# A change to a kernel

A Trainium2 kernel in Tile. Each change is traced through the code before it is run; then its result is given, and at the end why.

## The inputs

The reference program's inputs, by name, type and shape:

~~~text
x: float32 [8, 100, 512]
ctx_1024: float32 [8, 722, 512]
mask_BxS2_bk0: bool [8, 722]
L0_ffn_gate: float32 [512, 16]
L0_ffn_W1: float32 [16, 512, 1024]
L0_ffn_b1: float32 [16, 1024]
L0_ffn_W2: float32 [16, 1024, 512]
L0_ffn_b2: float32 [16, 512]
L1_xattn_ln_x_g: float32 [512]
L1_xattn_ln_x_b: float32 [512]
L1_xattn_ln_l_g: float32 [512]
L1_xattn_ln_l_b: float32 [512]
L1_xattn_q_gamma: float32 [64]
L1_xattn_k_gamma: float32 [64]
L1_xattn_W_q: float32 [512, 512]
L1_xattn_W_kv: float32 [512, 1024]
L1_xattn_W_out: float32 [512, 512]
L1_xattn_b_out: float32 [512]
L1_ffn_Wg: float32 [4, 512]
L1_ffn_bg: float32 [4]
L1_ffn_Wi: float32 [2048, 512]
L1_ffn_Wo: float32 [512, 2048]
L1_ffn_A: float32 [4, 4, 512]
L1_ffn_B: float32 [4, 2048, 4]
~~~

## The kernel

This version passes the check below. Parts that the changes do not touch are left out, as marked.

~~~python
from contextlib import ExitStack
import concourse.bass as bass
import concourse.tile as tile
from concourse import mybir
from concourse.bass import ds
from concourse.masks import make_identity
from concourse._compat import with_exitstack
F32 = mybir.dt.float32
U8 = mybir.dt.uint8
I32 = mybir.dt.int32
AF = mybir.ActivationFunctionType
ALU = mybir.AluOpType
AX = mybir.AxisListType
PSUM = bass.MemoryType.PSUM
P = 128
B, S, D = 8, 100, 512
S2 = 722
NTOK = B * S
NT = 7
NPAD = NT * P
DC = D // P
NE, HID = 16, 1024
HC = HID // P
TOPK = 3
CAPS = (256, 224) + (192,) * 5 + (160,) * 5 + (128,) * 4
BASES = tuple(sum(CAPS[:s]) for s in range(NE))
NROW, CMAX = sum(CAPS), CAPS[0]
NH, DH = 8, 64
NPAIR = NH // 2
KEYS = S2 + S
MW = (S2 + 3) // 4
KG = ((0, 4), (4, 7))
FE, FF, FTOPK = 4, 2048, 2
FC = FF // P
EPS = 1e-5
BIG = 1e30
FMAX = 3.4028234663852886e38
RC = 6
RLAST = S2 - (RC - 1) * P
KP, KC = 128, 7
KLAST = KEYS - (KC - 1) * KP
NCH, CW = 15, 49
LANES = NCH + 1
LAG = NCH - 1
NSTEP = S + LAG
GW = CW * (NCH + 1)
PIECES = (0, 17, 34, 51, 68, 85, 102, NSTEP)
JC = 4
def rows_of(c):
    return P if c < RC - 1 else RLAST
def key_rows(c):
    return KP if c < KC - 1 else KLAST
def tok_rows(t):
    return P if t < NT - 1 else NTOK - (NT - 1) * P
# ... lines 55 to 81 left out
):
    nc = tc.nc
    const = ctx.enter_context(tc.tile_pool(name="const", bufs=1))
    state = ctx.enter_context(tc.tile_pool(name="state", bufs=1))
    small = ctx.enter_context(tc.tile_pool(name="small", bufs=4))
    dist_d = tc.dram_tile([B, NSTEP + LANES - 1, GW], F32, name="dist_d")
    step_d = tc.dram_tile([NSTEP + LANES * B, B * GW], F32, name="step_d")
# ... lines 89 to 92 left out
    ident = const.tile([P, P], F32, name="ident")
    make_identity(nc, ident)
    ones = const.tile([P, P], F32, name="ones")
    nc.gpsimd.memset(ones, 1.0)
    lncol = const.tile([P, 4, DC], F32, name="lncol")
    nc.sync.dma_start(out=lncol, in_=ln_cols)
    gcol = const.tile([P, 2], F32, name="gcol")
    nc.sync.dma_start(out=gcol, in_=gamma_cols)
    qgs = const.tile([P, 1], F32, name="qgs")
    nc.vector.tensor_scalar_mul(qgs, gcol[:, 0:1], DH ** -0.5)
    X = state.tile([P, NT, D], F32, name="X")
# ... lines 104 to 107 left out
    def row_stats(rows, cnt, pool, tag):
        mv = pool.tile([P, cnt, 2], F32, tag=f"mv{tag}", name=f"mv{tag}")
        if any(r.shape[0] < P for r in rows):
            nc.gpsimd.memset(mv, 1.0)
        for i, r in enumerate(rows):
            n = r.shape[0]
            st = pool.tile([P, 6], F32, tag=f"st{tag}", name=f"st{tag}")
            nc.vector.bn_stats(st[:n], r)
            nc.vector.bn_aggr(mv[:n, i, :], st[:n])
        rstd = pool.tile([P, cnt], F32, tag=f"rs{tag}", name=f"rs{tag}")
# ... lines 118 to 120 left out
        shift = pool.tile([P, cnt], F32, tag=f"sh{tag}", name=f"sh{tag}")
        nc.vector.scalar_tensor_tensor(shift, mv[:, :, 0], -1.0, rstd, ALU.mult, ALU.mult)
        return rstd, shift
    def token_norm(work, psum, dst, scale=None, again=False):
        rstd, shift = row_stats([X[:, t, :] for t in range(NT)], NT, small, "t")
        if again:
            z = work.tile([P, NT, D], F32, tag="z", name="z", bufs=1)
            for t in range(NT):
                nc.scalar.activation(
                    z[:, t, :], X[:, t, :], AF.Identity, bias=shift[:, t : t + 1], scale=rstd[:, t : t + 1]
                )
            src = z
            rstd, shift = row_stats([z[:, t, :] for t in range(NT)], NT, small, "t")
        else:
            src = X
        for t in range(NT):
            xh = work.tile([P, D], F32, tag="xh", name="xh")
            nc.vector.tensor_scalar(
                xh, src[:, t, :], rstd[:, t : t + 1], shift[:, t : t + 1], ALU.mult, ALU.add
            )
            pt = psum.tile([P, D], F32, tag="mm", name="pt")
            for dc in range(DC):
                nc.tensor.transpose(pt[:, dc * P : (dc + 1) * P], xh[:, dc * P : (dc + 1) * P], ident)
            ptv = pt.rearrange("p (c n) -> p c n", c=DC)
            cols = ds(t * P, P)
            if again:
                for dc in range(DC):
                    nc.scalar.activation(
                        dst[:, dc, cols], ptv[:, dc, :], AF.Identity,
                        bias=lncol[:, 3, dc : dc + 1], scale=lncol[:, 2, dc : dc + 1],
                    )
            elif scale is None:
                nc.scalar.copy(dst[:, :, cols], ptv)
            else:
                nc.scalar.mul(dst[:, :, cols], ptv, scale)
    def softmax_rows(lg, ne, pool):
        mx = pool.tile([P, NT], F32, tag="smx", name="smx")
        nc.vector.tensor_reduce(mx, lg, AX.X, ALU.max)
        nc.vector.tensor_tensor(lg, lg, mx.unsqueeze(2).to_broadcast([P, NT, ne]), ALU.subtract)
        nc.scalar.activation(lg, lg, AF.Exp)
        sm = pool.tile([P, NT], F32, tag="ssm", name="ssm")
        nc.vector.tensor_reduce(sm, lg, AX.X, ALU.add)
        nc.vector.reciprocal(sm, sm)
        nc.vector.tensor_tensor(lg, lg, sm.unsqueeze(2).to_broadcast([P, NT, ne]), ALU.mult)
    def keep_topk(sc, ne, k, pool):
        tri = pool.tile([P, ne, ne], F32, tag="tri", name="tri")
# ... lines 167 to 173 left out
        ahead = pool.tile([P, NT, ne, ne], F32, tag="ahead", name="ahead")
        same = pool.tile([P, NT, ne, ne], F32, tag="same", name="same")
# ... lines 176 to 179 left out
        rank = pool.tile([P, NT, ne], F32, tag="rank", name="rank")
        nc.vector.tensor_reduce(rank, ahead, AX.X, ALU.add)
        nc.vector.scalar_tensor_tensor(sc, rank, float(k) - 0.5, sc, ALU.is_lt, ALU.mult)
    kv_scope = ctx.enter_context(ExitStack())
    kvw = kv_scope.enter_context(tc.tile_pool(name="kvw", bufs=1, side="right"))
    kps = kv_scope.enter_context(tc.tile_pool(name="kvpsum", bufs=4, space=PSUM, side="right"))
    wc = kvw.tile([P, DC, 2 * D], F32, name="wc")
    kbias = kvw.tile([P, D], F32, name="kbias")
    crstd = kvw.tile([P, B, RC], F32, name="crstd")
    far = const.tile([P, GW], F32, name="far")
    nc.gpsimd.memset(far, BIG)
    for r0, r1 in ((0, LAG), (LAG + S, NSTEP + LANES - 1)):
        nc.sync.dma_start(
            out=dist_d[:, r0:r1, :].rearrange("b r w -> r b w"), in_=far[: r1 - r0].unsqueeze(1).to_broadcast([r1 - r0, B, GW])
        )
    wave = ctx.enter_context(ExitStack())
    wv = wave.enter_context(tc.tile_pool(name="wave", bufs=1))
    dist = wv.tile([P, NSTEP, CW], F32, name="dist")
    C = wv.tile([P, NSTEP + 1, CW + 1], F32, name="C")
    with tc.tile_pool(name="dwork", bufs=2, side="right") as dw, tc.tile_pool(name="dpsum", bufs=4, space=PSUM) as dps:
        xm2 = dw.tile([P, DC, NPAD], F32, name="xm2", bufs=1)
        token_norm(dw, dps, xm2, scale=-2.0)
        pb = dps.tile([P, D], F32, tag="mm", name="pb")
        for dc in range(DC):
            xsq = dw.tile([P, NTOK], F32, tag="xsq", name="xsq")
# ... lines 205 to 210 left out
        bb = dw.tile([S, B], F32, name="bb", bufs=1)
        nc.vector.tensor_copy(bb, pb[:S, :B])
        dds = [dw.tile([S, GW], F32, name=f"dd{i}", bufs=1) for i in range(2)]
        for dd in dds:
            nc.gpsimd.memset(dd, BIG)
        def skewed(b):
            nc.scalar.dma_start(
                out=dist[b * LANES : (b + 1) * LANES],
                in_=bass.AP(
                    dist_d.tensor, dist_d.offset + b * (NSTEP + LANES - 1) * GW + NCH * CW,
                    [[GW - CW, LANES], [GW, NSTEP], [1, CW]],
                ),
            )
        for b in range(B):
            ct = dw.tile([P, DC, S2], F32, tag="ct", name="ct", bufs=4)
            nc.sync.dma_start(out=ct, in_=context_t[b].rearrange("(c p) i -> p c i", p=P))
            csq = dw.tile([P, DC, S2], F32, tag="csq", name="csq")
# ... lines 228 to 230 left out
            pd = [dps.tile([P, D], F32, tag="mm", name="pd") for _ in range(2)]
# ... lines 232 to 246 left out
            nc.scalar.dma_start(out=dist_d[b, LAG : LAG + S, :], in_=dd)
            if b > 0:
                skewed(b - 1)
        skewed(B - 1)
    zero = const.tile([P, D], F32, name="zero")
# ... lines 252 to 257 left out
    kvp = kv_scope.enter_context(tc.tile_pool(name="kv", bufs=2, side="right"))
    path = state.tile([B, S + 1], F32, name="path")
    vbias = state.tile([P, D], F32, name="vbias")
    vcol = state.tile([P, DC], F32, name="vcol")
    with tc.tile_pool(name="align", bufs=2) as al:
        two_i = al.tile([P, CW], F32, name="two_i", bufs=1)
        nc.gpsimd.iota(two_i, pattern=[[2, CW]], base=0, channel_multiplier=0, allow_small_or_imprecise_dtypes=True)
        two_i1 = al.tile([B, S2], F32, name="two_i1", bufs=1)
        nc.gpsimd.iota(two_i1, pattern=[[2, S2]], base=1, channel_multiplier=0, allow_small_or_imprecise_dtypes=True)
        lane = al.tile([P, B, LANES], F32, name="lane", bufs=1)
# ... lines 268 to 272 left out
        base = al.tile([P, 3], F32, name="base", bufs=1)
# ... lines 274 to 283 left out
        inner = al.tile([P, PIECES[1], CW], F32, name="inner", bufs=1)
        nc.gpsimd.memset(inner, 1.0)
        nc.gpsimd.memset(inner[:, :, 0:1], 0.0)
        def codes(s0, s1):
            sh = [P, s1 - s0, CW]
            up, diag, left = C[:, s0 + 1 : s1 + 1, 0:CW], C[:, s0:s1, 0:CW], C[:, s0:s1, 1 : CW + 1]
            u = al.tile(sh, F32, tag="u", name="u")
            v = al.tile(sh, F32, tag="v", name="v", bufs=1)
# ... lines 292 to 301 left out
        def over(k):
            return [i - i % LANES + min(i % LANES + k, LANES - 1) for i in range(32)]
        piece = 0
        for s in range(NSTEP):
            nc.vector.stream_shuffle(C[:, s + 1, 0:1], C[:, s, CW : CW + 1], over(1))
            best = al.tile([P, CW], F32, tag="best", name="best")
# ... lines 308 to 314 left out
        LEAD = LANES // 2
        last = al.tile([P, 2, LEAD + NSTEP], F32, name="last", bufs=1)
        moved = al.tile([P, LEAD + NSTEP], F32, name="moved", bufs=1)
# ... lines 318 to 328 left out
        for s0, s1 in zip(PIECES[-2::-1], PIECES[:0:-1]):
            F = C[:, s0 + 1 : s1 + 1, :]
# ... lines 331 to 335 left out
            nc.sync.dma_start(
                out=bass.AP(
                    step_d.tensor, step_d.offset + s0 * B * GW + B * GW - CW,
                    [[B * GW - CW, P], [B * GW, s1 - s0], [1, CW]],
                ),
                in_=dist[:, s0:s1, :],
            )
        nc.gpsimd.memset(path[:, S : S + 1], float(2 * (S2 - 1) + 1))
        third = al.tile([B, JC, S2], F32, name="third", bufs=1)
        rows = [t.rearrange("p s i -> p (s i)")[:B, : JC * S2].rearrange("p (j i) -> p j i", j=JC) for t in (C, dist)]
        rows.append(third)
        for n, j in enumerate(range(S - JC, -1, -JC)):
            scol = rows[(n + 2) % 3]
            nc.sync.dma_start(
                out=scol,
                in_=bass.AP(
                    step_d.tensor, step_d.offset + (LAG + j) * B * GW + (B - 1) * GW + CW,
                    [[LANES * B * GW - GW, B], [B * GW, JC], [1, S2]],
                ),
            )
            for i in range(JC - 1, -1, -1):
                junk = al.tile([B, S2], F32, tag="junk", name="junk", bufs=1)
                nc.vector.scalar_tensor_tensor(
                    junk, two_i1, path[:, j + i + 1 : j + i + 2], scol[:, i, :], ALU.is_le, ALU.mult,
                    accum_out=path[:, j + i : j + i + 1],
                )
    wave.close()
    with tc.tile_pool(name="sums", bufs=2) as sp, tc.tile_pool(name="spsum", bufs=4, space=PSUM) as sps:
        sel = sp.tile([B, B, P], F32, name="sel", bufs=1)
        nc.vector.tensor_copy(sel, ident[:B, :B].unsqueeze(2).to_broadcast([B, B, P]))
        pf = [sps.tile([P, D], F32, tag="mm", name="pf") for _ in range(2)]
# ... lines 367 to 372 left out
        fb = sp.tile([P, B, S + 1], F32, name="fb", bufs=1)
# ... lines 374 to 378 left out
        key = sp.tile([P, RC], F32, name="key", bufs=1)
# ... lines 380 to 382 left out
        on = sp.tile([P, RC, B, S], F32, name="on", bufs=1)
        for c in range(RC):
            below = sp.tile([P, B, S], F32, tag="below", name="below", bufs=1)
# ... lines 386 to 389 left out
        E = sp.tile([P, NT, D], F32, name="E", bufs=1)
        for b in range(B):
            cr = sp.tile([P, RC, D], F32, tag="cr2", name="cr2", bufs=3)
# ... lines 393 to 396 left out
            pe = sps.tile([P, D], F32, tag="mm", name="pe")
# ... lines 398 to 400 left out
            er = sp.tile([S, D], F32, tag="er", name="er")
# ... lines 402 to 411 left out
    xpool = ctx.enter_context(tc.tile_pool(name="xpool", bufs=1))
    xT = xpool.tile([P, DC, NPAD], F32, name="xT")
    def ranks(sc, ne, pool):
        other = sc.unsqueeze(2).to_broadcast([P, NT, ne, ne])
        own = sc.unsqueeze(3).to_broadcast([P, NT, ne, ne])
        ahead = pool.tile([P, NT, ne, ne], F32, tag="ahead", name="ahead")
        same = pool.tile([P, NT, ne, ne], F32, tag="same", name="same")
        nc.vector.tensor_tensor(ahead, other, own, ALU.is_gt)
        nc.vector.tensor_tensor(same, other, own, ALU.is_equal)
        nc.vector.tensor_tensor(same, same, tri.unsqueeze(1).to_broadcast([P, NT, ne, ne]), ALU.mult)
        nc.vector.tensor_tensor(ahead, ahead, same, ALU.add)
        rank = pool.tile([P, NT, ne], F32, tag="rank", name="rank")
        nc.vector.tensor_reduce(rank, ahead, AX.X, ALU.add)
        return rank
    halves = ((0, 4), (4, NT))
    with tc.tile_pool(name="moeg", bufs=1) as mg:
        xh = mg.tile([P, NT, D], F32, name="xh")
        b2r = mg.tile([NE, D], F32, name="b2r")
        nc.sync.dma_start(out=b2r, in_=b2)
        g = mg.tile([P, NT, NE], F32, name="g")
        gov = mg.tile([P, NT, NE], F32, name="gov")
        gk = mg.tile([P, NT, TOPK], F32, name="gk")
        seen = mg.tile([P, NT, TOPK], I32, name="seen")
        order = mg.tile([P, NE], I32, name="order")
        spill = mg.tile([P, 1], I32, name="spill")
        with tc.tile_pool(name="route", bufs=1) as mr, tc.tile_pool(name="rpsum", bufs=2, space=PSUM) as rps:
            wgate = mr.tile([P, DC, NE], F32, name="wgate")
            nc.sync.dma_start(out=wgate, in_=gate.rearrange("(c p) e -> p c e", p=P))
            tri = mr.tile([P, NE, NE], F32, name="tri")
# ... lines 441 to 445 left out
            before = mr.tile([P, P], F32, name="before")
# ... lines 447 to 451 left out
            real = mr.tile([P, NT], F32, name="real")
# ... lines 453 to 457 left out
            num = mr.tile([P, NE], F32, name="num")
            nc.gpsimd.iota(num, pattern=[[1, NE]], base=0, channel_multiplier=0, allow_small_or_imprecise_dtypes=True)
            spare = mr.tile([P, NT, TOPK], F32, name="spare")
# ... lines 461 to 464 left out
            caps = mr.tile([P, 2, NE], F32, name="caps")
# ... lines 466 to 469 left out
            pl = rps.tile([P, D], F32, tag="pl", name="pl", bufs=1)
            for t in range(NT):
# ... lines 472 to 474 left out
                pt = rps.tile([P, D], F32, tag="mm", name="pt")
# ... lines 476 to 487 left out
            chosen = mr.tile([P, NT, NE], F32, name="chosen")
# ... lines 489 to 491 left out
            upto = mr.tile([P, NT + 1, NE], F32, name="upto")
# ... lines 493 to 495 left out
            pw = rps.tile([P, D], F32, tag="mm", name="pw")
# ... lines 497 to 502 left out
            nth = mr.tile([P, NT + 1, NE], F32, name="nth")
# ... lines 504 to 507 left out
            ea = mr.tile([P, NE, NE], F32, name="ea")
            eb = mr.tile([P, NE, NE], F32, name="eb")
# ... lines 510 to 513 left out
            slot = mr.tile([P, NE], F32, name="slot")
# ... lines 515 to 519 left out
            eat = mr.tile([P, NE, NE], F32, name="eat")
# ... lines 521 to 525 left out
            orderf = mr.tile([P, NE], F32, name="orderf")
            nc.vector.tensor_reduce(orderf, eat, AX.X, ALU.add)
            nc.vector.tensor_copy(order, orderf)
            mine = mr.tile([P, 2, NE], F32, name="mine")
# ... lines 530 to 532 left out
            left = mr.tile([P, NE], F32, name="left")
            nc.vector.tensor_tensor(left, count, mine[:, 0, :], ALU.subtract)
            nc.vector.tensor_scalar_max(left, left, 0.0)
            spillf = mr.tile([P, 1], F32, name="spillf")
            nc.vector.tensor_reduce(spillf, left, AX.X, ALU.add)
            nc.vector.tensor_copy(spill, spillf)
            fits = mr.tile([P, NT, NE], F32, name="fits")
# ... lines 540 to 542 left out
            at = mr.tile([P, NT, NE], F32, name="at")
# ... lines 544 to 547 left out
            pick = mr.tile([P, NT, TOPK, NE], F32, name="pick")
# ... lines 549 to 551 left out
            placed = mr.tile([P, NT, TOPK], F32, name="placed")
            nc.vector.tensor_reduce(placed, pick, AX.X, ALU.add)
            part = mr.tile(wide, F32, name="part")
            nc.vector.tensor_tensor(part, pick, at.unsqueeze(2).to_broadcast(wide), ALU.mult)
            row = mr.tile([P, NT, TOPK], F32, name="row")
            nc.vector.tensor_reduce(row, part, AX.X, ALU.add)
            miss = mr.tile([P, NT, TOPK], F32, name="miss")
            nc.vector.tensor_scalar(miss, placed, -1.0, 1.0, ALU.mult, ALU.add)
            gone = mr.tile([P, NT, TOPK], F32, name="gone")
            nc.vector.tensor_tensor(gone, miss, spare, ALU.mult)
            nc.vector.tensor_tensor(gone, gone, row, ALU.add)
            sent = mr.tile([P, NT, TOPK], I32, name="sent")
# ... lines 564 to 578 left out
            gs = small.tile([P, NT], F32, tag="gs", name="gs")
# ... lines 580 to 587 left out
            gT = mr.tile([NE, NPAD], F32, name="gT")
            for t in range(NT):
                pg = rps.tile([P, D], F32, tag="mm", name="pg")
                nc.tensor.transpose(pg[:NE, :P], g[:, t, :], ident)
                nc.scalar.copy(gT[:, t * P : (t + 1) * P], pg[:NE, :P])
            for t in range(NT):
                n = tok_rows(t)
                po = rps.tile([P, D], F32, tag="mm", name="po")
# ... lines 596 to 598 left out
        mean = kvw.tile([P, P], F32, name="mean")
        nc.gpsimd.memset(mean, 1.0 / D)
        for half, dst in ((0, kbias), (1, vbias)):
            pb = kps.tile([P, D], F32, tag="mm", name="kvb")
# ... lines 603 to 608 left out
        pb = kps.tile([P, D], F32, tag="mm", name="kvc")
# ... lines 610 to 618 left out
        cm = kvw.tile([P, 2 * D], F32, name="cm")
        for half in range(2):
            pb = kps.tile([P, D], F32, tag="mm", name="kvm")
# ... lines 622 to 628 left out
        eps = kvw.tile([P, 1], F32, name="eps")
        nc.gpsimd.memset(eps, EPS)
        nc.gpsimd.memset(crstd, 1.0)
        minus = kvw.tile([P, 3 * NH], F32, name="minus")
        nc.gpsimd.memset(minus, -1.0)
        def invert(a, w):
            y, e = w[:, 0, :], w[:, 1, :]
            nc.gpsimd.tensor_tensor(y, a, minus[:, : a.shape[1]], ALU.pow)
            nc.gpsimd.tensor_tensor(e, a, y, ALU.mult)
            nc.gpsimd.tensor_scalar(e, e, -1.0, 2.0, ALU.mult, ALU.add)
            nc.gpsimd.tensor_tensor(a, y, e, ALU.mult)
        def deviations(b):
            tot = kvp.tile([P, 2, RC], F32, tag="tot", name="tot")
            cw = kvp.tile([P, RC, D], F32, tag="cr", name="cr", bufs=1)
            nc.gpsimd.dma_start(
                out=cw[:, : RC - 1, :], in_=context[b, : (RC - 1) * P, :].rearrange("(c p) d -> p c d", p=P)
            )
            nc.gpsimd.dma_start(out=cw[:RLAST, RC - 1, :], in_=context[b, (RC - 1) * P :, :])
            for c in range(RC):
                n = rows_of(c)
                cr = cw[:, c, :]
                junk = kvp.tile([P, D], F32, tag="crj", name="crj", bufs=1)
                nc.scalar.activation(junk[:n], cr[:n], AF.Identity, accum_out=tot[:n, 0, c : c + 1])
                nc.gpsimd.tensor_scalar(tot[:n, 0, c : c + 1], tot[:n, 0, c : c + 1], -1.0 / D, 0.0, ALU.mult, ALU.add)
                nc.scalar.activation(
                    junk[:n], cr[:n], AF.Square, bias=tot[:n, 0, c : c + 1], accum_out=tot[:n, 1, c : c + 1]
                )
                nc.scalar.activation(
                    crstd[:n, b, c : c + 1], tot[:n, 1, c : c + 1], AF.Sqrt, bias=eps[:n], scale=1.0 / D
                )
            invert(crstd[:, b, :], kvp.tile([P, 2, RC], F32, tag="inv", name="inv"))
        def products(b, ct, c0):
            k = kvp.tile([P, 3, D], F32, tag="k", name="k")
            vr = kvp.tile([P, 3, D], F32, tag="vr", name="vr")
            sq = kvp.tile([P, 3, NH, DH], F32, tag="sq", name="sq", bufs=1)
            for c in range(c0, c0 + 3):
                rs = crstd[:, b, c : c + 1]
                pk = kps.tile([P, D], F32, tag="mm", name="pk")
                pv = kps.tile([P, D], F32, tag="mm", name="pv")
                for ps, lo in ((pk, 0), (pv, D)):
                    for dc in range(DC):
                        nc.tensor.matmul(
                            ps, ct[:, dc, c * P : (c + 1) * P], wc[:, dc, lo : lo + D], start=dc == 0, stop=dc == DC - 1
                        )
                kc = k[:, c - c0, :]
                nc.scalar.mul(kc, pk, rs)
                nc.gpsimd.tensor_tensor(kc, kc, kbias, ALU.add)
                sc = sq[:, c - c0]
                nc.scalar.activation(sc, kc.rearrange("p (h d) -> p h d", h=NH), AF.Square)
                for w in (32, 16, 8):
                    nc.gpsimd.tensor_tensor(sc[:, :, :w], sc[:, :, :w], sc[:, :, w : 2 * w], ALU.add)
                nc.scalar.mul(vr[:, c - c0, :], pv, rs)
            full = 3 if c0 == 0 else 2
            nc.scalar.dma_start(
                out=v_d[b, c0 * P : (c0 + full) * P, :].rearrange("(c p) d -> p c d", p=P), in_=vr[:, :full, :]
            )
            if c0 > 0:
                for r0, r1 in ((0, RLAST // 16 * 16), (RLAST // 16 * 16, RLAST)):
                    nc.scalar.dma_start(out=v_d[b, (RC - 1) * P + r0 : (RC - 1) * P + r1, :], in_=vr[r0:r1, 2, :])
            rk = small.tile([P, 3, NH], F32, tag="rk", name="rk")
            for w in (4, 2):
                nc.gpsimd.tensor_tensor(sq[:, :, :, :w], sq[:, :, :, :w], sq[:, :, :, w : 2 * w], ALU.add)
            nc.gpsimd.tensor_tensor(rk, sq[:, :, :, 0], sq[:, :, :, 1], ALU.add)
            nc.scalar.activation(rk, rk, AF.Sqrt, scale=1.0 / DH)
            nc.gpsimd.tensor_scalar_max(rk, rk, 1e-8)
            invert(rk.rearrange("p c h -> p (c h)"), kvp.tile([P, 2, 3 * NH], F32, tag="invk", name="invk"))
            return b, c0, k, rk
        def keys(b, c0, k, rk):
            kt = kvp.tile([P, NPAIR, 3 * P], F32, tag="kt", name="kt", bufs=1)
            for c in range(3):
                kh = k[:, c, :].rearrange("p (h d) -> p h d", h=NH)
                nc.gpsimd.tensor_tensor(kh, kh, rk[:, c, :].unsqueeze(2).to_broadcast([P, NH, DH]), ALU.mult)
                ptk = kps.tile([P, D], F32, tag="mm", name="ptk")
                ptv = ptk.rearrange("p (c n) -> p c n", c=NPAIR)
                for hp in range(NPAIR):
                    nc.tensor.transpose(ptv[:, hp, :], k[:, c, hp * P : (hp + 1) * P], ident)
                nc.scalar.activation(kt[:, :, c * P : (c + 1) * P], ptv, AF.Copy, scale=gcol[:, 1:2])
            w = min(S2 - c0 * P, 3 * P)
            nc.scalar.dma_start(out=k_d[b, :, :, c0 * P : c0 * P + w], in_=kt[:, :, :w])
        behind = None
        for b in range(B):
            deviations(b)
            ct = kvp.tile([P, DC, RC * P], F32, tag="ctk", name="ctk")
# ... lines 712 to 720 left out
        with tc.tile_pool(name="moew", bufs=2) as mw, tc.tile_pool(name="moeh", bufs=2) as mh, tc.tile_pool(
            name="mpsum", bufs=2, space=PSUM
        ) as mps:
            for s in range(NE):
# ... lines 725 to 727 left out
                xr = mh.tile([P, 2, D], F32, tag="xr", name="xr", bufs=3)
                for i, (r, n) in enumerate(parts):
                    nc.sync.dma_start(out=xr[:n, i, :], in_=xs_d[base + r : base + r + n, :])
                b1t = mh.tile([P, HC], F32, tag="b1t", name="b1t")
                nc.sync.dma_start(out=b1t, in_=b1[ds(e, 1)].rearrange("o p c -> (o p) c"))
                w1t = mw.tile([P, DC, HID], F32, tag="w1", name="w1t")
                nc.sync.dma_start(out=w1t, in_=w1[ds(e, 1)].rearrange("o (c p) h -> p (o c) h", p=P))
                w2t = mw.tile([P, HC, D], F32, tag="w2", name="w2t")
                nc.sync.dma_start(out=w2t, in_=w2[ds(e, 1)].rearrange("o (c p) d -> p (o c) d", p=P))
                px = mps.tile([P, DC, CMAX], F32, tag="px", name="px", bufs=1)
# ... lines 738 to 740 left out
                xe = mh.tile([P, DC, CMAX], F32, tag="xe", name="xe")
                nc.vector.tensor_copy(xe[:, :, :cap], px[:, :, :cap])
                hT = mh.tile([P, HC, CMAX], F32, tag="hT", name="hT")
                for hc in range(HC):
                    ph = mps.tile([P, D], F32, tag="ph", name="ph")
# ... lines 746 to 751 left out
                yT = mh.tile([P, DC, CMAX], F32, tag="yT", name="yT")
                for dh in range(2):
                    py = mps.tile([P, 2, CMAX], F32, tag="py", name="py2")
# ... lines 755 to 761 left out
                yr = mh.tile([P, 2, D], F32, tag="yr", name="yr")
                for i, (r, n) in enumerate(parts):
                    pr = mps.tile([P, D], F32, tag="pr", name="pyr")
# ... lines 765 to 768 left out
            for t in range(NT):
                n = tok_rows(t)
                for k in range(TOPK):
                    back = mh.tile([P, D], F32, tag="back", name="back", bufs=4)
# ... lines 773 to 780 left out
        with tc.If(some > 0):
            with tc.tile_pool(name="spw", bufs=1) as mw, tc.tile_pool(name="sph", bufs=2) as mh, tc.tile_pool(
                name="sppsum", bufs=4, space=PSUM
            ) as mps:
                with tc.For_i(0, NE, 1) as e:
                    b1t = mh.tile([P, HC], F32, tag="b1t", name="sb1t")
                    nc.sync.dma_start(out=b1t, in_=b1[ds(e, 1)].rearrange("o p c -> (o p) c"))
                    w1t = mw.tile([P, DC, HID], F32, tag="w1", name="sw1t")
                    nc.sync.dma_start(out=w1t, in_=w1[ds(e, 1)].rearrange("o (c p) h -> p (o c) h", p=P))
                    w2t = mw.tile([P, HC, D], F32, tag="w2", name="sw2t")
                    nc.sync.dma_start(out=w2t, in_=w2[ds(e, 1)].rearrange("o (c p) d -> p (o c) d", p=P))
                    for t0, t1 in halves:
                        lo, hi = t0 * P, min(t1 * P, NTOK)
                        hT = mh.tile([P, HC, D], F32, tag="hT", name="shT", bufs=1)
                        for hc in range(HC):
                            ph = mps.tile([P, D], F32, tag="mm", name="sph_", bufs=4)
# ... lines 797 to 804 left out
                        for t in range(t0, t1):
                            n = tok_rows(t)
                            po = mps.tile([P, D], F32, tag="po", name="spo", bufs=4)
# ... lines 808 to 815 left out
    with tc.tile_pool(name="attnw", bufs=1) as aw:
        wo = aw.tile([P, DC, D], F32, name="wo")
        bo = aw.tile([P, D], F32, name="bo")
        wkv = aw.tile([P, DC, 2 * D], F32, name="wkv")
        qt = aw.tile([P, NPAIR, NTOK], F32, name="qt")
        oT = aw.tile([P, DC, NTOK], F32, name="oT")
        with tc.tile_pool(name="qkv", bufs=2) as qp, tc.tile_pool(name="qpsum", bufs=4, space=PSUM) as qps:
            wq = qp.tile([P, DC, D], F32, name="wq", bufs=1)
# ... lines 824 to 828 left out
            pbo = qps.tile([P, D], F32, tag="mm", name="pbo")
# ... lines 830 to 837 left out
            for b in range(B):
                cols = ds(b * S, S)
                pq = qps.tile([P, D], F32, tag="mm", name="pq")
                pk = qps.tile([P, D], F32, tag="mm", name="apk")
                pv = qps.tile([P, D], F32, tag="mm", name="apv")
# ... lines 843 to 845 left out
                vr = qp.tile([S, D], F32, tag="avr", name="avr")
                nc.vector.tensor_tensor(vr, pv[:S], vbias[:S], ALU.subtract)
                nc.sync.dma_start(out=v_d[b, S2:, :], in_=vr)
                rq = small.tile([S, 2, NH], F32, tag="rq", name="rq")
                for i, ps in enumerate((pq, pk)):
                    sq = qp.tile([S, D], F32, tag="asq", name="asq")
# ... lines 852 to 856 left out
                for i, ps in enumerate((pq, pk)):
                    qn = qp.tile([S, D], F32, tag="qn", name="qn")
# ... lines 859 to 862 left out
                    pt = qps.tile([P, D], F32, tag="tr", name="apt")
# ... lines 864 to 868 left out
                    else:
                        kl = qp.tile([P, NPAIR, S], F32, tag="kl", name="kl")
                        nc.scalar.activation(kl, ptv[:, :, :S], AF.Copy, scale=gcol[:, 1:2])
                        nc.sync.dma_start(out=k_d[b, :, :, S2:], in_=kl)
        with tc.tile_pool(name="attn", bufs=2) as at, tc.tile_pool(name="apsum", bufs=2, space=PSUM) as aps:
            sel = at.tile([P, NH, KP], F32, name="sel", bufs=1)
            nc.vector.tensor_copy(sel, ident[:, :NH].unsqueeze(2).to_broadcast([P, NH, KP]))
            nc.vector.tensor_copy(sel[DH:], ident[DH:, DH : DH + NH].unsqueeze(2).to_broadcast([DH, NH, KP]))
            mt = at.tile([KP, B, 2], I32, name="mt", bufs=1)
            nc.sync.dma_start(out=mt, in_=mask_t.rearrange("p (b w) -> p b w", b=B))
            mk = at.tile([KP, B, 8], F32, name="mk", bufs=1)
# ... lines 880 to 883 left out
            neg = at.tile([S, 2, P], F32, name="neg", bufs=1)
            nc.gpsimd.memset(neg, 0.0)
            def load(b):
                kt = at.tile([P, NPAIR, KEYS], F32, tag="akt", name="akt", bufs=3)
                nc.sync.dma_start(out=kt, in_=k_d[b])
                mw = at.tile([S, MW], I32, tag="mw", name="mw")
                nc.sync.dma_start(out=mw, in_=mask[b].partition_broadcast(S))
                mb = at.tile([S, KEYS], F32, tag="mb", name="mb")
                nc.gpsimd.memset(mb[:, S2:], 0.0)
                nc.vector.tensor_scalar(mb[:, :S2], mw.bitcast(U8)[:, :S2], -1.0, FMAX, ALU.add, ALU.mult)
                va = at.tile([KP, KC, D], F32, tag="va", name="va")
# ... lines 895 to 899 left out
                mx = small.tile([S, 2, NH], F32, tag="mx", name="mx")
                return dict(b=b, kt=kt, mb=mb, va=va, mx=mx)
            def maxima(st, hp, half):
                b, lo, hi = st["b"], *((0, D), (D, KEYS))[half]
                ps = [aps.tile([P, D], F32, tag="sc", name="psc") for _ in range(2)]
# ... lines 905 to 910 left out
                for i in range(2):
                    junk = at.tile([S, D], F32, tag="junk", name="junk")
# ... lines 913 to 917 left out
            def negated(st):
                row = neg[:, st["b"] % 2, :]
                for c0 in (0, DH):
                    nc.vector.tensor_tensor(row[:, c0 : c0 + NH], st["mx"][:, 0, :], st["mx"][:, 1, :], ALU.max)
                nc.vector.tensor_scalar_mul(row, row, -1.0)
                pn = aps.tile([P, D], F32, tag="tr", name="pn", bufs=1)
                nc.tensor.transpose(pn[:, :S], row, ident[:S, :S])
                st["neg"] = at.tile([P, S], F32, tag="negt", name="negt")
                nc.vector.tensor_copy(st["neg"], pn[:, :S])
            def weights(st, hp, c0, c1):
                b, nk = st["b"], c1 - c0
                ps = aps.tile([P, 2, D], F32, tag="st", name="pst")
# ... lines 930 to 943 left out
                et = at.tile([KP, 4, 2, S], F32, tag="et", name="et", bufs=4)
# ... lines 945 to 951 left out
            def sums(st, hp, c0, c1, et):
                if hp == 0 and c0 == 0:
                    st["po"] = aps.tile([P, NPAIR, S], F32, tag="po", name="apo", bufs=1)
                    st["ws"] = at.tile([P, NPAIR, 2, S], F32, tag="ws", name="ws")
# ... lines 956 to 964 left out
                if c0 == 0:
                    st["two"] = at.tile([P, 2, 2, S], F32, tag="two", name="two")
                    nc.gpsimd.tensor_tensor(st["two"], et[:, 0:2], et[:, 2:4], ALU.add)
# ... lines 968 to 972 left out
            def finish(st):
                pw = aps.tile([P, D], F32, tag="tr", name="pws", bufs=1)
                for i in range(2):
                    nc.tensor.matmul(
                        pw[i * DH : (i + 1) * DH, : NPAIR * S].rearrange("p (c n) -> p c n", c=NPAIR), ones[:, :DH],
                        st["ws"][:, :, i, :], start=True, stop=True,
                    )
                rs = at.tile([P, NPAIR, S], F32, tag="rs", name="rs", bufs=1)
                nc.vector.reciprocal(rs, pw[:, : NPAIR * S].rearrange("p (c n) -> p c n", c=NPAIR))
                nc.vector.tensor_tensor(oT[:, :, st["b"] * S : (st["b"] + 1) * S], st["po"], rs, ALU.mult)
            def project(t):
                n = tok_rows(t)
                py = aps.tile([P, D], F32, tag="tr", name="py", bufs=1)
                for dc in range(DC):
                    nc.tensor.matmul(
                        py[:n], oT[:, dc, t * P : t * P + n], wo[:, dc, :], start=dc == 0, stop=dc == DC - 1
                    )
                nc.vector.tensor_tensor(X[:n, t, :], X[:n, t, :], py[:n], ALU.add)
# ... lines 991 to 1017 left out
    with tc.tile_pool(name="ffn", bufs=1) as fp, tc.tile_pool(name="ffnt", bufs=3) as ft, tc.tile_pool(
        name="fpsum", bufs=2, space=PSUM
    ) as fps:
        wi = fp.tile([P, DC, FF], F32, name="wi")
        wot = fp.tile([P, FC, D], F32, name="wot")
# ... lines 1023 to 1028 left out
        wgt = fp.tile([P, DC, FE], F32, name="wgt")
        nc.gpsimd.dma_start(out=wgt, in_=wg_t.rearrange("(c p) e -> p c e", p=P))
        bgr = fp.tile([P, FE], F32, name="bgr")
        nc.gpsimd.dma_start(out=bgr, in_=bg.partition_broadcast(P))
        at_ = fp.tile([P, DC, P], F32, name="at_")
        nc.gpsimd.dma_start(out=at_, in_=a_t.rearrange("(c p) r -> p c r", p=P))
        bt = fp.tile([P, FF], F32, name="bt")
        nc.gpsimd.dma_start(out=bt, in_=b_t)
        token_norm(ft, fps, xT)
        pl = fps.tile([P, D], F32, tag="mm", name="fpl")
# ... lines 1039 to 1044 left out
        w = fp.tile([P, NT, FE], F32, name="w")
# ... lines 1046 to 1051 left out
        wT = fp.tile([FE, NPAD], F32, name="wT")
        for t in range(NT):
            pg = fps.tile([P, D], F32, tag="mm", name="fpg")
            nc.tensor.transpose(pg[:FE, :P], w[:, t, :], ident)
            nc.scalar.copy(wT[:, t * P : (t + 1) * P], pg[:FE, :P])
        fsel = fp.tile([FE, FE, P], F32, name="fsel")
        nc.vector.tensor_copy(fsel, ident[:FE, :FE].unsqueeze(2).to_broadcast([FE, FE, P]))
        N2 = NTOK // 2
        wb = fp.tile([P, FE, NTOK], F32, name="wb")
        low = fp.tile([P, NTOK], F32, name="low")
        for hh in range(2):
            cols = ds(hh * N2, N2)
            for e in range(FE):
                pw = fps.tile([P, D], F32, tag="mm", name="pw")
                nc.tensor.matmul(pw[:, :N2], fsel[:, e, :], wT[:, cols], start=True, stop=True)
                nc.scalar.copy(wb[:, e, cols], pw[:, :N2])
            pr = fps.tile([P, D], F32, tag="mm", name="pr")
# ... lines 1069 to 1073 left out
        hw = fp.tile([P, FC, NTOK], F32, name="hw")
        for fc in range(FC):
            for hh in range(2):
                cols = ds(hh * N2, N2)
                pb = fps.tile([P, D], F32, tag="mm", name="fpb")
# ... lines 1079 to 1083 left out
                base = ft.tile([P, N2], F32, tag="base", name="base")
                nc.scalar.copy(base, pb[:, :N2])
                for e in range(FE):
                    plo = fps.tile([P, D], F32, tag="lo", name="plo", bufs=4)
# ... lines 1088 to 1091 left out
                    z = ft.tile([P, N2], F32, tag="z", name="z")
# ... lines 1093 to 1098 left out
        for t in range(NT):
            n = tok_rows(t)
            po = fps.tile([P, D], F32, tag="mm", name="fpo")
# ... lines 1102 to 1105 left out
            res = ft.tile([P, D], F32, tag="res", name="res")
# ... lines 1107 to 1150 left out
def kernel(**inputs):
# ... lines 1152 to 1155 left out
    for name, a in _layout(inputs).items():
        arrays[f"in_{name}"] = a
        args.append(nc.dram_tensor(f"in_{name}", a.shape, mybir.dt.from_np(a.dtype), kind="ExternalInput").ap())
    args.append(nc.dram_tensor("out_0", (NTOK, D), F32, kind="ExternalOutput").ap())
# ... lines 1160 to 1164 left out
~~~

## The check

Each version is built for the chip and then run in the instruction-level simulator with its race detector on. The run must end, and the outputs must be finite and agree with the reference within bounds. A version can fail by a data race, a semaphore race, a deadlock, NaN or inf, wrong values, a read of memory that it has not written, or a refusal by the build. The simulator fills memory that was never written with NaN and refuses most reads of bytes that still belong to an earlier tile. Tile gives a tile its slot at its first write; tiles of one tag take their slots in the order in which the code first writes them, while other ready work may be reordered; a deadlock over slots is found when the kernel is built.

## Change 1, to the kernel above

~~~diff
--- before.py
+++ after.py
@@ -84,8 +84,8 @@
     const = ctx.enter_context(tc.tile_pool(name="const", bufs=1))
     state = ctx.enter_context(tc.tile_pool(name="state", bufs=1))
     small = ctx.enter_context(tc.tile_pool(name="small", bufs=4))
-    dist_d = tc.dram_tile([B, NSTEP + LANES - 1, GW], F32, name="dist_d")
-    step_d = tc.dram_tile([NSTEP + LANES * B, B * GW], F32, name="step_d")
+    dist_d = tc.dram_tile([NSTEP + LANES * B, B * GW], F32, name="dist_d")
+    step_d = tc.dram_tile([P, NSTEP, CW], F32, name="step_d")
     k_d = tc.dram_tile([B, P, NPAIR, KEYS], F32, name="k_d")
     v_d = tc.dram_tile([B, KEYS, D], F32, name="v_d")
     xs_d = tc.dram_tile([NROW + NPAD * TOPK, D], F32, name="xs_d")
@@ -182,21 +182,27 @@
         nc.vector.scalar_tensor_tensor(sc, rank, float(k) - 0.5, sc, ALU.is_lt, ALU.mult)
     kv_scope = ctx.enter_context(ExitStack())
     kvw = kv_scope.enter_context(tc.tile_pool(name="kvw", bufs=1, side="right"))
-    kps = kv_scope.enter_context(tc.tile_pool(name="kvpsum", bufs=4, space=PSUM, side="right"))
     wc = kvw.tile([P, DC, 2 * D], F32, name="wc")
     kbias = kvw.tile([P, D], F32, name="kbias")
     crstd = kvw.tile([P, B, RC], F32, name="crstd")
     far = const.tile([P, GW], F32, name="far")
     nc.gpsimd.memset(far, BIG)
+    RW = B * GW
+    spread = []
     for r0, r1 in ((0, LAG), (LAG + S, NSTEP + LANES - 1)):
-        nc.sync.dma_start(
-            out=dist_d[:, r0:r1, :].rearrange("b r w -> r b w"), in_=far[: r1 - r0].unsqueeze(1).to_broadcast([r1 - r0, B, GW])
+        spread.append(
+            nc.sync.dma_start(
+                out=bass.AP(
+                    dist_d.tensor, dist_d.offset + r0 * RW + RW - GW, [[RW, r1 - r0], [LANES * RW - GW, B], [1, GW]]
+                ),
+                in_=far[: r1 - r0].unsqueeze(1).to_broadcast([r1 - r0, B, GW]),
+            )
         )
     wave = ctx.enter_context(ExitStack())
     wv = wave.enter_context(tc.tile_pool(name="wave", bufs=1))
     dist = wv.tile([P, NSTEP, CW], F32, name="dist")
     C = wv.tile([P, NSTEP + 1, CW + 1], F32, name="C")
-    with tc.tile_pool(name="dwork", bufs=2, side="right") as dw, tc.tile_pool(name="dpsum", bufs=4, space=PSUM) as dps:
+    with tc.tile_pool(name="dwork", bufs=2, side="right") as dw, tc.tile_pool(name="dpsum", bufs=6, space=PSUM) as dps:
         xm2 = dw.tile([P, DC, NPAD], F32, name="xm2", bufs=1)
         token_norm(dw, dps, xm2, scale=-2.0)
         pb = dps.tile([P, D], F32, tag="mm", name="pb")
@@ -213,14 +219,8 @@
         dds = [dw.tile([S, GW], F32, name=f"dd{i}", bufs=1) for i in range(2)]
         for dd in dds:
             nc.gpsimd.memset(dd, BIG)
-        def skewed(b):
-            nc.scalar.dma_start(
-                out=dist[b * LANES : (b + 1) * LANES],
-                in_=bass.AP(
-                    dist_d.tensor, dist_d.offset + b * (NSTEP + LANES - 1) * GW + NCH * CW,
-                    [[GW - CW, LANES], [GW, NSTEP], [1, CW]],
-                ),
-            )
+        pst = dps.tile([P, B * 2 * RC], F32, name="pst", bufs=1)
+        mom = dw.tile([P, B, 2, RC], F32, name="mom", bufs=1)
         for b in range(B):
             ct = dw.tile([P, DC, S2], F32, tag="ct", name="ct", bufs=4)
             nc.sync.dma_start(out=ct, in_=context_t[b].rearrange("(c p) i -> p c i", p=P))
@@ -228,6 +228,15 @@
             nc.scalar.activation(csq, ct, AF.Square)
             nc.vector.tensor_tensor(csq[:, 0:2, :], csq[:, 0:2, :], csq[:, 2:4, :], ALU.add)
             nc.vector.tensor_tensor(csq[:, 0, :], csq[:, 0, :], csq[:, 1, :], ALU.add)
+            nc.vector.tensor_tensor(csq[:, 2:4, :], ct[:, 0:2, :], ct[:, 2:4, :], ALU.add)
+            nc.vector.tensor_tensor(csq[:, 2, :], csq[:, 2, :], csq[:, 3, :], ALU.add)
+            for k, src in ((0, 2), (1, 0)):
+                for c in range(RC):
+                    n, at = rows_of(c), (b * 2 + k) * RC + c
+                    nc.tensor.matmul(
+                        pst[:n, at : at + 1], csq[:, src, c * P : c * P + n], ones[:, 0:1],
+                        start=b == k == c == 0, stop=b == B - 1 and k == 1 and c == RC - 1,
+                    )
             pd = [dps.tile([P, D], F32, tag="mm", name="pd") for _ in range(2)]
             cols = ((0, D), (D, S2))
             for i, (lo, hi) in enumerate(cols):
@@ -244,10 +253,17 @@
                     dd[:, CW + lo : CW + hi], pd[i][:S, : hi - lo], bb[:, b : b + 1], 0.0, ALU.add, ALU.max
                 )
             nc.scalar.activation(dd[:, CW : CW + S2], dd[:, CW : CW + S2], AF.Sqrt)
-            nc.scalar.dma_start(out=dist_d[b, LAG : LAG + S, :], in_=dd)
-            if b > 0:
-                skewed(b - 1)
-        skewed(B - 1)
+            r0, c0 = LAG + b * LANES, (B - 1 - b) * GW
+            spread.append(nc.scalar.dma_start(out=dist_d[r0 : r0 + S, c0 : c0 + GW], in_=dd))
+        for i, one in enumerate(spread):
+            for two in spread[:i]:
+                tc.declare_no_dep(one.ins, two.ins, reason="batches and margins do not overlap")
+        nc.vector.tensor_scalar(mom, pst.rearrange("p (b k c) -> p b k c", b=B, k=2), 1.0 / D, None, ALU.mult)
+        nc.vector.tensor_tensor(crstd, mom[:, :, 0, :], mom[:, :, 0, :], ALU.mult)
+        nc.vector.tensor_tensor(crstd, mom[:, :, 1, :], crstd, ALU.subtract)
+        nc.vector.tensor_scalar(crstd, crstd, 0.0, EPS, ALU.max, ALU.add)
+        nc.scalar.activation(crstd, crstd, AF.Sqrt)
+        nc.vector.reciprocal(crstd, crstd)
     zero = const.tile([P, D], F32, name="zero")
     nc.gpsimd.memset(zero, 0.0)
     nc.gpsimd.dma_start(
@@ -256,14 +272,18 @@
     )
     nc.gpsimd.dma_start(out=ys_d[NROW : NROW + 1, :], in_=zero[0:1])
     kvp = kv_scope.enter_context(tc.tile_pool(name="kv", bufs=2, side="right"))
+    kps = kv_scope.enter_context(tc.tile_pool(name="kvpsum", bufs=4, space=PSUM, side="right"))
     path = state.tile([B, S + 1], F32, name="path")
     vbias = state.tile([P, D], F32, name="vbias")
     vcol = state.tile([P, DC], F32, name="vcol")
     with tc.tile_pool(name="align", bufs=2) as al:
         two_i = al.tile([P, CW], F32, name="two_i", bufs=1)
         nc.gpsimd.iota(two_i, pattern=[[2, CW]], base=0, channel_multiplier=0, allow_small_or_imprecise_dtypes=True)
-        two_i1 = al.tile([B, S2], F32, name="two_i1", bufs=1)
-        nc.gpsimd.iota(two_i1, pattern=[[2, S2]], base=1, channel_multiplier=0, allow_small_or_imprecise_dtypes=True)
+        two_i1 = al.tile([B, NCH * CW], F32, name="two_i1", bufs=1)
+        nc.gpsimd.iota(
+            two_i1, pattern=[[-2 * CW, NCH], [2, CW]], base=2 * CW * LAG + 1, channel_multiplier=0,
+            allow_small_or_imprecise_dtypes=True,
+        )
         lane = al.tile([P, B, LANES], F32, name="lane", bufs=1)
         nc.gpsimd.iota(
             lane, pattern=[[0, B], [-2 * CW, LANES]], base=2 * CW * LAG, channel_multiplier=0,
@@ -303,6 +323,12 @@
             return [i - i % LANES + min(i % LANES + k, LANES - 1) for i in range(32)]
         piece = 0
         for s in range(NSTEP):
+            if s == PIECES[piece]:
+                s1 = PIECES[piece + 1]
+                nc.sync.dma_start(
+                    out=dist[:, s:s1, :],
+                    in_=bass.AP(dist_d.tensor, dist_d.offset + s * RW + RW - CW, [[RW - CW, P], [RW, s1 - s], [1, CW]]),
+                )
             nc.vector.stream_shuffle(C[:, s + 1, 0:1], C[:, s, CW : CW + 1], over(1))
             best = al.tile([P, CW], F32, tag="best", name="best")
             nc.vector.tensor_tensor(best, C[:, s, 1 : CW + 1], C[:, s, 0:CW], ALU.min)
@@ -333,32 +359,25 @@
                 F[:, :, 1:], dist[:, s0:s1, :], carry[:, s0:s1].unsqueeze(2).to_broadcast([P, s1 - s0, CW]), ALU.max
             )
             nc.vector.tensor_tensor(dist[:, s0:s1, :], F[:, :, 1:], F[:, :, :CW], ALU.subtract)
+            nc.sync.dma_start(out=step_d[:, s0:s1, :], in_=dist[:, s0:s1, :])
+        nc.gpsimd.memset(path[:, S : S + 1], float(2 * (S2 - 1) + 1))
+        W = NCH * CW
+        more = al.tile([B, 4, W], F32, name="more", bufs=1)
+        rows = [C.rearrange("p s i -> p (s i)")[:B, i * W : (i + 1) * W] for i in range(7)]
+        rows += [more[:, i, :] for i in range(4)]
+        for j in range(S - 1, -1, -1):
+            scol = rows[j % len(rows)]
             nc.sync.dma_start(
-                out=bass.AP(
-                    step_d.tensor, step_d.offset + s0 * B * GW + B * GW - CW,
-                    [[B * GW - CW, P], [B * GW, s1 - s0], [1, CW]],
+                out=scol.rearrange("b (c i) -> b c i", c=NCH),
+                in_=bass.AP(
+                    step_d.tensor, step_d.offset + (j + LAG) * CW,
+                    [[LANES * NSTEP * CW, B], [(NSTEP - 1) * CW, NCH], [1, CW]],
                 ),
-                in_=dist[:, s0:s1, :],
-            )
-        nc.gpsimd.memset(path[:, S : S + 1], float(2 * (S2 - 1) + 1))
-        third = al.tile([B, JC, S2], F32, name="third", bufs=1)
-        rows = [t.rearrange("p s i -> p (s i)")[:B, : JC * S2].rearrange("p (j i) -> p j i", j=JC) for t in (C, dist)]
-        rows.append(third)
-        for n, j in enumerate(range(S - JC, -1, -JC)):
-            scol = rows[(n + 2) % 3]
-            nc.sync.dma_start(
-                out=scol,
-                in_=bass.AP(
-                    step_d.tensor, step_d.offset + (LAG + j) * B * GW + (B - 1) * GW + CW,
-                    [[LANES * B * GW - GW, B], [B * GW, JC], [1, S2]],
-                ),
-            )
-            for i in range(JC - 1, -1, -1):
-                junk = al.tile([B, S2], F32, tag="junk", name="junk", bufs=1)
-                nc.vector.scalar_tensor_tensor(
-                    junk, two_i1, path[:, j + i + 1 : j + i + 2], scol[:, i, :], ALU.is_le, ALU.mult,
-                    accum_out=path[:, j + i : j + i + 1],
-                )
+            )
+            junk = al.tile([B, W], F32, tag="junk", name="junk", bufs=1)
+            nc.vector.scalar_tensor_tensor(
+                junk, two_i1, path[:, j + 1 : j + 2], scol, ALU.is_le, ALU.mult, accum_out=path[:, j : j + 1]
+            )
     wave.close()
     with tc.tile_pool(name="sums", bufs=2) as sp, tc.tile_pool(name="spsum", bufs=4, space=PSUM) as sps:
         sel = sp.tile([B, B, P], F32, name="sel", bufs=1)
@@ -626,41 +645,10 @@
             nc.scalar.copy(cm[:, half * D : (half + 1) * D], pb)
         for dc in range(DC):
             nc.gpsimd.tensor_tensor(wc[:, dc, :], wc[:, dc, :], cm, ALU.subtract)
-        eps = kvw.tile([P, 1], F32, name="eps")
-        nc.gpsimd.memset(eps, EPS)
-        nc.gpsimd.memset(crstd, 1.0)
-        minus = kvw.tile([P, 3 * NH], F32, name="minus")
-        nc.gpsimd.memset(minus, -1.0)
-        def invert(a, w):
-            y, e = w[:, 0, :], w[:, 1, :]
-            nc.gpsimd.tensor_tensor(y, a, minus[:, : a.shape[1]], ALU.pow)
-            nc.gpsimd.tensor_tensor(e, a, y, ALU.mult)
-            nc.gpsimd.tensor_scalar(e, e, -1.0, 2.0, ALU.mult, ALU.add)
-            nc.gpsimd.tensor_tensor(a, y, e, ALU.mult)
-        def deviations(b):
-            tot = kvp.tile([P, 2, RC], F32, tag="tot", name="tot")
-            cw = kvp.tile([P, RC, D], F32, tag="cr", name="cr", bufs=1)
-            nc.gpsimd.dma_start(
-                out=cw[:, : RC - 1, :], in_=context[b, : (RC - 1) * P, :].rearrange("(c p) d -> p c d", p=P)
-            )
-            nc.gpsimd.dma_start(out=cw[:RLAST, RC - 1, :], in_=context[b, (RC - 1) * P :, :])
-            for c in range(RC):
-                n = rows_of(c)
-                cr = cw[:, c, :]
-                junk = kvp.tile([P, D], F32, tag="crj", name="crj", bufs=1)
-                nc.scalar.activation(junk[:n], cr[:n], AF.Identity, accum_out=tot[:n, 0, c : c + 1])
-                nc.gpsimd.tensor_scalar(tot[:n, 0, c : c + 1], tot[:n, 0, c : c + 1], -1.0 / D, 0.0, ALU.mult, ALU.add)
-                nc.scalar.activation(
-                    junk[:n], cr[:n], AF.Square, bias=tot[:n, 0, c : c + 1], accum_out=tot[:n, 1, c : c + 1]
-                )
-                nc.scalar.activation(
-                    crstd[:n, b, c : c + 1], tot[:n, 1, c : c + 1], AF.Sqrt, bias=eps[:n], scale=1.0 / D
-                )
-            invert(crstd[:, b, :], kvp.tile([P, 2, RC], F32, tag="inv", name="inv"))
         def products(b, ct, c0):
             k = kvp.tile([P, 3, D], F32, tag="k", name="k")
             vr = kvp.tile([P, 3, D], F32, tag="vr", name="vr")
-            sq = kvp.tile([P, 3, NH, DH], F32, tag="sq", name="sq", bufs=1)
+            rk = kvp.tile([P, 3, NH], F32, tag="rk", name="rk")
             for c in range(c0, c0 + 3):
                 rs = crstd[:, b, c : c + 1]
                 pk = kps.tile([P, D], F32, tag="mm", name="pk")
@@ -673,10 +661,6 @@
                 kc = k[:, c - c0, :]
                 nc.scalar.mul(kc, pk, rs)
                 nc.gpsimd.tensor_tensor(kc, kc, kbias, ALU.add)
-                sc = sq[:, c - c0]
-                nc.scalar.activation(sc, kc.rearrange("p (h d) -> p h d", h=NH), AF.Square)
-                for w in (32, 16, 8):
-                    nc.gpsimd.tensor_tensor(sc[:, :, :w], sc[:, :, :w], sc[:, :, w : 2 * w], ALU.add)
                 nc.scalar.mul(vr[:, c - c0, :], pv, rs)
             full = 3 if c0 == 0 else 2
             nc.scalar.dma_start(
@@ -685,16 +669,18 @@
             if c0 > 0:
                 for r0, r1 in ((0, RLAST // 16 * 16), (RLAST // 16 * 16, RLAST)):
                     nc.scalar.dma_start(out=v_d[b, (RC - 1) * P + r0 : (RC - 1) * P + r1, :], in_=vr[r0:r1, 2, :])
-            rk = small.tile([P, 3, NH], F32, tag="rk", name="rk")
-            for w in (4, 2):
-                nc.gpsimd.tensor_tensor(sq[:, :, :, :w], sq[:, :, :, :w], sq[:, :, :, w : 2 * w], ALU.add)
-            nc.gpsimd.tensor_tensor(rk, sq[:, :, :, 0], sq[:, :, :, 1], ALU.add)
+            junk = kvp.tile([P, DH], F32, tag="kjunk", name="kjunk", bufs=1)
+            for c in range(3):
+                for h in range(NH):
+                    nc.scalar.activation(
+                        junk, k[:, c, h * DH : (h + 1) * DH], AF.Square, accum_out=rk[:, c, h : h + 1]
+                    )
             nc.scalar.activation(rk, rk, AF.Sqrt, scale=1.0 / DH)
-            nc.gpsimd.tensor_scalar_max(rk, rk, 1e-8)
-            invert(rk.rearrange("p c h -> p (c h)"), kvp.tile([P, 2, 3 * NH], F32, tag="invk", name="invk"))
             return b, c0, k, rk
         def keys(b, c0, k, rk):
             kt = kvp.tile([P, NPAIR, 3 * P], F32, tag="kt", name="kt", bufs=1)
+            nc.vector.tensor_scalar_max(rk, rk, 1e-8)
+            nc.vector.reciprocal(rk, rk)
             for c in range(3):
                 kh = k[:, c, :].rearrange("p (h d) -> p h d", h=NH)
                 nc.gpsimd.tensor_tensor(kh, kh, rk[:, c, :].unsqueeze(2).to_broadcast([P, NH, DH]), ALU.mult)
@@ -707,7 +693,6 @@
             nc.scalar.dma_start(out=k_d[b, :, :, c0 * P : c0 * P + w], in_=kt[:, :, :w])
         behind = None
         for b in range(B):
-            deviations(b)
             ct = kvp.tile([P, DC, RC * P], F32, tag="ctk", name="ctk")
             nc.gpsimd.memset(ct[:, :, S2:], 0.0)
             nc.gpsimd.dma_start(out=ct[:, :, :S2], in_=context_t[b].rearrange("(c p) i -> p c i", p=P))
~~~

### Trace

1. The hunks, in order.
 - DRAM: `dist_d` becomes [114+128, 8*784] and `step_d` becomes [128, 114, 49].
 - `kps` moves down. The margins are written skewed and collected in `spread`. `dpsum` goes to bufs=6.
 - `skewed` goes. New tiles `pst` (PSUM, [128, 96]) and `mom` appear.
 - Batch loop: two sums in `csq`, then 12 matmuls per batch into columns of `pst`.
 - `dd` is stored skewed and pairs in `spread` are declared independent. `crstd` is computed from `pst`.
 - `kps` is opened after `kvp`. `two_i1` becomes [8, 735] in lane order.
 - `dist` is loaded per piece inside the wave. `step_d` is stored plainly, and the path loop reads one j at a time into 11 row buffers.
 - `deviations`, `invert`, `eps`, `minus` and `memset(crstd, 1.0)` are removed. `rk` comes from `accum_out` and is inverted on Vector.

2. `dist_d` indices. RW=6272. The margin write puts batch b at row r+16b, column 6272-784-784b. The `dd` store uses row 14+16b and column (7-b)*784, the same block.
 - b=0: rows 14..113, columns 5488..6271. b=7: rows 126..225, columns 0..783. The margins reach row 128+112=240, below 242.
 - The read for partition p, step s is row s+p, column 6272-49(p+1). p=0: 6223. p=127: column 0, row up to 240. For p=16b+l this is local row s+l, column (15-l)*49, equal to the old `NCH * CW` start minus l*CW.
 - Local rows 0..128 are all written: 0..13, 14..113, 114..128.

3. Does `declare_no_dep` drop a needed order? Every pair in `spread` is a write against a write. Two batches use different column blocks; within a batch the margins and the `dd` rows are disjoint. The loads of `dist` are not in the list, and neither is the reuse of the two `dd` buffers, so those orders remain.

4. The load inside the wave tests `s == PIECES[piece]`. At s=0, piece=0 it loads 0..16. The line that advances `piece` is not printed; if it advances once a piece is finished, s=17 loads 17..33 and s=102 loads 102..113. Each piece of `dist` then has all of its bytes before `codes` is called on it. The printed lines give no reason against it.

5. `step_d`. The read takes partition 16b+c, step j+14-c. For j=99, c=0 that is step 113; for j=0, c=14 it is step 0. The old layout had row s+p equal to 14+j+16b, so the step is the same. `two_i1` is 2*49*(14-c)+2i+1. Context index 722 gives 1445, above the initial path of 1443, so the padding is multiplied by zero. Seven slices of C use 5145 of 5750 elements. j=99 takes slice 0, j=98 takes slice 10, and j=88 reuses slice 0 after its Vector reader, a tracked dependency.

6. Space. `dpsum` needs 6 banks for `mm` and one for `pst`, 7 of 8, since `kps` is not open yet. Later `kps` 4 and `spsum` 4 make 8. In `align`, `more` replaces `third` at +208 bytes, and `two_i1` and `junk` add 52 each, about 312 bytes. `mom` is 384 bytes. The `kv` pool loses `sq` and `cr`. The growth is small and the full total cannot be formed from printed lines.

7. Accumulation bits in `pst`. The only start is b=k=c=0, with n=128, so the bank's bits are cleared in all four quadrants. Every later matmul goes to its own column: b=0,k=0,c=1 to column 1; b=4,k=1,c=0 to column 54; b=7,k=1,c=5 to column 95. The Trainium skill's PSUM page says that a matmul without first_mm overwrites where the bit is clear, so each column gets its own sum. No other group shares the bank. The operands are legal: K=128, M=n, N=1, fp32 output.

8. `csq`: squares are folded into halves 0 and 1, then into slice 0. Halves 2..3 are then reused for the plain sum, folded into slice 2. The matmul sources 2 (mean) and 0 (square) match k=0 and k=1, and `mom` matches that order.

9. Who writes all of `pst` before `nc.vector.tensor_scalar(mom, pst.rearrange(...), 1.0 / D, ...)`? The output is `pst[:n, at : at + 1]` with `n = rows_of(c)`.
 - c=0..4: n=128. c=5: n = 722-640 = 82.
 - So columns 5, 11, 17, ..., 95 are written on partitions 0..81 only. Partitions 82..127 of those 16 columns get nothing.
 - `pst` is a new name, so an unchanged left-out line cannot fill it, and the diff has no memset for it. The first_mm clears bits and not data.
 - On partitions 82..95 a write may set the quadrant's bit, but the data is untouched; 96..127 are in a quadrant that it does not reach.
 - The Vector instruction reads all 128 partitions and all 96 columns.

10. Does something close this? The removed path had `nc.gpsimd.memset(crstd, 1.0)` and its Sqrt wrote only `crstd[:n, ...]`, so its tail rows were 1.0 before `invert` and stayed 1.0 after it. Now `mom[82:, b, :, 5]` takes never-written PSUM, NaN in the simulator. That part of `mom` goes through mult, subtract, max, add, Sqrt and reciprocal into `crstd[82:, b, 5]`. Whether `ALU.max` with 0.0 would replace a NaN is not stated in the Trainium skill, but the read and the NaN in `mom` come earlier. Later, `nc.scalar.mul(kc, pk, rs)` uses all 128 rows: the tail of `ct` is zero, and if a NaN got this far, 0 times NaN would be NaN in `k`, then in the transpose. The stores of `v_d` and `k_d` cut the tail off, but only after these instructions.

11. The remaining places. `rk` in `kv` with bufs=2 lives as long as `k`, also bufs=2. `accum_out` fills all 24 columns before Sqrt. `tensor_scalar_max` then `reciprocal` on Vector follow the ACT write through a tracked dependency. `eps` and `minus` have no printed user left.

12. Weighing. The addressing, the bank count and the dependency declarations hold. The read of `pst` on partitions 82..127 at c=5 touches bytes that no instruction writes, on every schedule, and before the wave's results matter. The forecast is a failure at that read, named as never-written memory; the same fault could instead be reported as a NaN on the way.

Verdict before the run: it reads memory that it has not written, or goes out of bounds (chance of passing: 14 in 100).

### Result

The version read memory that it had not written, or went out of bounds.

~~~text
RuntimeError: Attempt to read data for psum tensor pst_247 (id: 9) accessed memory that's partially uninitialized
~~~

## Why change 1 failed

Another version passed the same check. Against the failing version:

~~~diff
--- before.py
+++ after.py
@@ -231,11 +231,11 @@
             nc.vector.tensor_tensor(csq[:, 2:4, :], ct[:, 0:2, :], ct[:, 2:4, :], ALU.add)
             nc.vector.tensor_tensor(csq[:, 2, :], csq[:, 2, :], csq[:, 3, :], ALU.add)
             for k, src in ((0, 2), (1, 0)):
-                for c in range(RC):
+                for c in (*range(1, RC), 0):
                     n, at = rows_of(c), (b * 2 + k) * RC + c
                     nc.tensor.matmul(
                         pst[:n, at : at + 1], csq[:, src, c * P : c * P + n], ones[:, 0:1],
-                        start=b == k == c == 0, stop=b == B - 1 and k == 1 and c == RC - 1,
+                        start=b == k == 0 and c == 1, stop=b == B - 1 and k == 1 and c == 0,
                     )
             pd = [dps.tile([P, D], F32, tag="mm", name="pd") for _ in range(2)]
             cols = ((0, D), (D, S2))
@@ -258,10 +258,14 @@
         for i, one in enumerate(spread):
             for two in spread[:i]:
                 tc.declare_no_dep(one.ins, two.ins, reason="batches and margins do not overlap")
-        nc.vector.tensor_scalar(mom, pst.rearrange("p (b k c) -> p b k c", b=B, k=2), 1.0 / D, None, ALU.mult)
-        nc.vector.tensor_tensor(crstd, mom[:, :, 0, :], mom[:, :, 0, :], ALU.mult)
-        nc.vector.tensor_tensor(crstd, mom[:, :, 1, :], crstd, ALU.subtract)
-        nc.vector.tensor_scalar(crstd, crstd, 0.0, EPS, ALU.max, ALU.add)
+        pstv = pst.rearrange("p (b k c) -> p b k c", b=B, k=2)
+        nc.gpsimd.memset(crstd, 1.0)
+        for c0, c1 in ((0, RC - 1), (RC - 1, RC)):
+            m, r = mom[: rows_of(c0), :, :, c0:c1], crstd[: rows_of(c0), :, c0:c1]
+            nc.vector.tensor_scalar(m, pstv[: rows_of(c0), :, :, c0:c1], 1.0 / D, None, ALU.mult)
+            nc.vector.tensor_tensor(r, m[:, :, 0, :], m[:, :, 0, :], ALU.mult)
+            nc.vector.tensor_tensor(r, m[:, :, 1, :], r, ALU.subtract)
+            nc.vector.tensor_scalar(r, r, 0.0, EPS, ALU.max, ALU.add)
         nc.scalar.activation(crstd, crstd, AF.Sqrt)
         nc.vector.reciprocal(crstd, crstd)
     zero = const.tile([P, D], F32, name="zero")
~~~

`pst` is new, and its only writers are the matmuls with output `pst[:n, at : at + 1]`, where `n = rows_of(c)`. For c=5, n = 722-640 = 82, so columns 5, 11, ..., 95 (16 of 96) are never written on partitions 82..127. After the batches, `nc.vector.tensor_scalar(mom, pst.rearrange(...), 1.0 / D, ...)` reads all 128 partitions of all 96 columns. The message names `pst_247` as "partially uninitialized", which fits 46 partitions of those columns. The deciding rule is the check's, as the message shows: each byte that a Vector instruction reads must have been written.

The passing kernel had no `pst`. It set `crstd` to 1.0, its Sqrt wrote only `crstd[:n, b, c : c + 1]`, and `invert` then ran on all rows and left the tail at 1.0.

In the repair, `mom[: rows_of(c0), :, :, c0:c1]` and `pstv[: rows_of(c0), :, :, c0:c1]`, run for (0, 5) and (5, 6), read 128 and then 82 partitions. `nc.gpsimd.memset(crstd, 1.0)` gives the tail a defined value before the whole-tile Sqrt and reciprocal. The repair also issues the matmuls in the order c=1..5, 0 and moves `start` and `stop` to c=1 and c=0. The same bytes of `pst` are written in either order, so that hunk does not fill the unwritten rows; whether it is needed was not run alone. The bounded read is what removes the access to unwritten bytes.

A chip would read stale PSUM, since the Trainium skill's PSUM page says that data persists. Ordinary finite leftovers give a finite factor, the zeroed tail of `ct` cancels it, and the stores drop those rows. A stale NaN or inf could reach the fp32 transposes through `k`, so harm there is unclear and not run.

The trace in hindsight. The forecast was right. Step 9 decided it, with n=82 at c=5 against a read of 128 partitions; the printed tensor name confirms it. 

Step 4 rests on the left-out line that advances `piece`, and step 6 on a space total that could not be formed. The passing version shares both code paths, so its pass settles these doubts for the check, along with the skewed addressing and the declared independence. Step 10's spread of NaN beyond `mom` was not run, because the run stopped at the read of `pst`. Whether `ALU.max` replaces a NaN stays open. No second fault was named.

To carry over. When per-chunk matmuls with a short last chunk fill columns of one new PSUM tile, compare the partitions written in each column with those the evacuating instruction reads. When a removed path began with a memset, find what now defines the tail rows.
